# Layer-normed cross-attention followed by a routed mixture-of-experts feed-forward block

A Trainium2 kernel in raw Bass, and a series of changes to it. Each change is traced through the code, then its result is given.

The kernel handles 16 x 256 tokens as eight tiles of 512. Each engine has its own program, and walk drives all five through the same sequence of step(T, c, odd) calls: one call does feed-forward chunk c of tile T, the later attention and routing work of tile T + 1 and the early attention work of tile T + 2. PROLOGUE fills this pipeline with partial steps for tiles 0 and 1. Most products are three matmuls over hi and lo parts: PE writes a PSUM bank, ACT copies out the hi part, and DVE subtracts it to get the lo part. SP issues the DMAs, Pool does powers, normalisation and gating, and the named semaphores in S, read as running counts, order everything.

## The inputs

The reference program's inputs, by name, type and shape:

~~~text
x: float32 [16, 256, 128]
ctx_768: float32 [16, 64, 96]
L0_xattn_Wq: float32 [128, 512]
L0_xattn_Wk: float32 [96, 512]
L0_xattn_Wv: float32 [96, 512]
L0_xattn_Wout: float32 [512, 128]
L0_xattn_bout: float32 [128]
L0_ffn_W_router: float32 [128, 8]
L0_ffn_W_gate: float32 [8, 128, 256]
L0_ffn_b_gate: float32 [8, 256]
L0_ffn_W_up: float32 [8, 128, 256]
L0_ffn_b_up: float32 [8, 256]
L0_ffn_W_out: float32 [8, 256, 128]
L0_ffn_b_out: float32 [8, 128]
~~~

## The kernel

This version passes the check below. Parts that the changes do not touch are left out, as marked.

~~~python
from contextlib import ExitStack
import concourse.bass as bass
from concourse import mybir
F32 = mybir.dt.float32
F32R = mybir.dt.float32r
U32 = mybir.dt.uint32
ALU = mybir.AluOpType
ACT = mybir.ActivationFunctionType
AX_X = mybir.AxisListType.X
P = 128
EPS = 1e-5
NORM_EPS = 1e-8
def xattn_moe_kernel(nc, x, ctx_in, Wq, Wk, Wv, Wout, bout, Wr, Wg, bg, Wu, bu, Wo, bo, out):
    NB, SEQ, D = x.shape
    _, J, CD = ctx_in.shape
    INNER = Wq.shape[1]
    DH = 64
    H = INNER // DH
    HP = H // 2
    E, _, M = Wg.shape
    MC = M // P
    TOK = 512
    KT = TOK // P
    BT = TOK // SEQ
    NT = NB * SEQ // TOK
    CH = E * MC
    HB = H // 2
    SCALE = DH ** -0.5
    LAG = 3
    WB_PARTS = ((0, 1), (1, 4), (4, 8))
    NHB = 4
    PAIR = 2 * BT * J
# ... lines 33 to 35 left out
    ctxT_dram = [nc.dram_tensor(f"ctxT_{n}_scratch", (CD, (NT + 1) * BT * J), F32, kind="Internal").ap() for n in ("hi", "lo")]
    w_dram = nc.dram_tensor("expert_weights_scratch", (E, TOK), F32, kind="Internal").ap()
    with ExitStack() as stack:
        def sb(name, shape, dt=F32):
            return stack.enter_context(nc.sbuf_tensor(name, shape, dt))
        def sem(name):
            return stack.enter_context(nc.semaphore(name))
# ... lines 43 to 121 left out
        def gate_sb(c):
            return ffn_tmp[:, c % 2, :]
        def gw_sb(c):
            return ffn_tmp[:, 2 + c % 2, :]
        def h_sb(c):
            return ffn_tmp[:, 4 + c % 2, :]
        def bank(name):
            return stack.enter_context(nc.psum_tensor(name, [P, 512], F32))
# ... lines 130 to 148 left out
        S = {n: sem(n) for n in names}
        def wait(eng, name, value):
            if not isinstance(value, int) or value > 0:
                eng.wait_ge(S[name], value)
        def live(t):
            return t is not None and (not isinstance(t, int) or 0 <= t < NT)
        def first(t):
            return isinstance(t, int) and t == 0
        def prologue(t):
            return isinstance(t, int) and t < 2
        def ahead(t):
            return t if isinstance(t, int) else t % NT
        def walk(eng, step):
            for half, c in PROLOGUE:
                if half == 0:
                    step(-2, c, 0)
                elif half == 1:
                    step(-1, c, 1, early_on=False)
                else:
                    step(-1, c, 1, main_on=False)
            for c in range(5):
                step(0, c, 0)
            with eng.Fori(0, NT // 2 - 1) as pair:
                T = pair * 2
                for c in range(5, CH):
                    step(T, c, 0)
                for c in range(CH):
                    step(T + 1, c, 1)
                for c in range(5):
                    step(T + 2, c, 0)
            for c in range(5, CH):
                step(NT - 2, c, 0)
            for c in range(CH):
                step(NT - 1, c, 1)
            for c in range(5):
                step(NT, c, 0)
        PROLOGUE = ((0, 8), (0, 9), (2, 3), (0, 10), (0, 11), (0, 12), (0, 13), (0, 14), (0, 15), (1, 0), (2, 4), (1, 1), (2, 7), (1, 2), (1, 3), (1, 4), (1, 5), (1, 6), (2, 8), (1, 7), (2, 9), (1, 8), (2, 10), (1, 9), (1, 10), (1, 11), (2, 11), (1, 12), (2, 12), (1, 13), (2, 13), (1, 14), (2, 14), (1, 15), (2, 15))
        def as_f32(ap):
            return ap.bitcast(F32)
        def folded(n):
            return (S_ps, O_ps, gate_ps[0], gate_ps[1])[n][0:CD, :].rearrange("p (q d) -> p q d", d=D)
        def a_bank(tile, q):
            return ((O_ps, S_ps, up_ps[0], up_ps[1]) if prologue(tile) else (O_ps, S_ps) * 2)[q]
        def xT_bank(tile):
            return up_ps[1] if prologue(tile) and not first(tile) else T_ps
        def s_bank(tile, k):
            return up_ps[0] if prologue(tile) and k % 2 else S_ps
        def b_bank(tile, q):
            return gate_ps[q] if prologue(tile) else O_ps
        def pT_bank(tile, k):
            return T_ps if k % 2 == 0 else y_ps if first(tile) else O_ps
        def ot_bank(tile, b):
            return up_ps[0] if first(tile) and b == 1 else O_ps
        block = stack.enter_context(nc.Block())
        @block.sync
        def _(sp):
            sp.dma_start(probs[:, 0, :, :].rearrange("p h j -> p (h j)"), Wq).then_inc(S["wq_loaded"], 16)
            sp.dma_start(probs[0:CD, 1, :, :].rearrange("p h j -> p (h j)"), Wk).then_inc(S["wk_loaded"], 16)
            sp.dma_start(x1[:, :, :, :].rearrange("p a k d -> p (a k d)")[:, 0:8 * CD].rearrange("p (s c) -> p s c", c=CD),
                         ctx_in.rearrange("b j c -> (b j) c").rearrange("(s p) c -> p s c", p=P)
                         ).then_inc(S["ctx_loaded"], 16)
            sp.dma_start(x_raw[:, 0, :, :], x_t[0]).then_inc(S["x_loaded"], 16)
            sp.dma_start(probs[0:CD, 2, :, :].rearrange("p h j -> p (h j)"), Wv).then_inc(S["wv_loaded"], 16)
            sp.dma_start(probs[:, 3, :, :].rearrange("p h j -> p (h j)").rearrange("p (s d) -> p s d", d=D),
                         Wout.rearrange("(s p) d -> p s d", p=P)).then_inc(S["wout_loaded"], 16)
            sp.dma_start(bgu_raw[0:CH, :], bg.rearrange("e (m p) -> (e m) p", p=P)).then_inc(S["small_loaded"], 16)
            sp.dma_start(bgu_raw[CH:2 * CH, :], bu.rearrange("e (m p) -> (e m) p", p=P)).then_inc(S["small_loaded"], 16)
            sp.dma_start(bout_col[:, :], bout.rearrange("(d a) -> d a", a=1)).then_inc(S["small_loaded"], 16)
            sp.dma_start(wr_raw[:, :], Wr).then_inc(S["small_loaded"], 16)
            for n in range(3):
                sp.dma_start(bo_raw[n * E:(n + 1) * E, :], bo).then_inc(S["bo_loaded"], 16)
            sp.wait_ge(S["x_loaded"], 16)
            sp.dma_start(x_raw[:, 1, :, :], x_t[1]).then_inc(S["x_loaded"], 16)
            sp.dma_start(wb[:, 0:4, :].rearrange("p a n -> p (a n)").rearrange("p (e m) -> p e m", e=E),
                         Wg.rearrange("e p m -> p e m")).then_inc(S["ffn_w_loaded"], 16)
            sp.dma_start(wb[:, 4:8, :].rearrange("p a n -> p (a n)").rearrange("p (e m) -> p e m", e=E),
                         Wu.rearrange("e p m -> p e m")).then_inc(S["ffn_w_loaded"], 16)
            sp.dma_start(ffn_tmp[:, 0:4, :].rearrange("p a n -> p (a n)").rearrange("p (c d) -> p c d", d=D),
                         Wo.rearrange("e (m p) d -> p (e m) d", p=P)).then_inc(S["ffn_w_loaded"], 16)
            sp.wait_ge(S["bo_lo_ready"], 1)
            sp.dma_start(as_f32(bo_hhl[0:2 * E, :]), as_f32(bo_hi[0:2 * E, :])).then_inc(S["bo_ready"], 16)
            sp.dma_start(as_f32(bo_hhl[2 * E:3 * E, :]), as_f32(bo_lo[2 * E:3 * E, :])).then_inc(S["bo_ready"], 16)
            sp.wait_ge(S["prep_ctx_lo"], 2)
            sp.dma_start(ctxT_dram[0][:, 0:NB * J], as_f32(ctxT_hi)).then_inc(S["ctxT_saved"], 16)
            sp.dma_start(ctxT_dram[1][:, 0:NB * J], as_f32(ctxT_lo)).then_inc(S["ctxT_saved"], 16)
            sp.wait_ge(S["ctxT_saved"], 32)
            def step(T, c, odd, main_on=True, early_on=True):
                y_of, main, early = T - 1, T + 1 if main_on else None, T + 2 if early_on else None
                def index(t):
                    return t if isinstance(t, int) else sp.snap(t)
                if c == 4 and live(y_of):
                    at = index(y_of)
                    sp.wait_ge(S["y_added"], y_of + 1)
                    sp.dma_start(out_t[at], y_out[:, :, :]).then_inc(S["y_stored"], 16)
                if c == 7 and live(main) and live(T + 3):
                    at = index(ahead(T + 3))
                    sp.wait_ge(S["x1_ready"], main * 2 + 2)
                    sp.dma_start(x_raw[:, 1 - odd, :, :], x_t[at]).then_inc(S["x_loaded"], 16)
                if c in (8, 10) and live(early):
                    q = (c - 8) // 2
                    sp.wait_ge(S["b_lo_done"], early * 2 + q + 1)
                    wait(sp, "ot_ready", early * 2)
                    for b in range(BT):
                        for par in range(2):
                            for src, dst in ((bs_hi, b_hi), (bs_lo, b_lo)):
                                sp.dma_start(
                                    as_f32(dst[par * J:(par + 1) * J, b, 2 * q:2 * q + 2, :]),
                                    as_f32(src[b * J:(b + 1) * J, 4 * q:4 * q + 4, :]).rearrange(
                                        "p (n r) d -> p n r d", r=2)[:, :, par, :]).then_inc(S["b_moved"], 16)
                if c == 11 and live(early) and live(T + 3) and odd:
                    at = index(ahead(T + 3) * (BT * J))
                    sp.wait_ge(S["b_ready"], early * 2 + 2)
                    cols = slice(at, at + PAIR) if isinstance(T, int) else bass.ds(at, PAIR)
                    sp.dma_start(as_f32(ctxc_hi[:, :]), ctxT_dram[0][:, cols]).then_inc(S["ctxc_loaded"], 16)
                    sp.dma_start(as_f32(ctxc_lo[:, :]), ctxT_dram[1][:, cols]).then_inc(S["ctxc_loaded"], 16)
                if c == 14 and live(main):
                    sp.wait_ge(S["wT_done"], main * 2 + 1)
                    sp.dma_start(w_dram, wT[3 * E:4 * E, :]).then_inc(S["w_saved"], 16)
                    sp.wait_ge(S["w_saved"], main * 16 + 16)
                    if isinstance(main, int) and main == 0:
                        sp.wait_ge(S["w_lo_ready"], 2)
                    for n, (e0, e1) in enumerate(WB_PARTS):
                        if e1 == E:
                            wait(sp, "gw_done", T * CH + CH)
                        sp.dma_start(wb[:, e0:e1, :], w_dram[e0:e1, :].partition_broadcast(P)
                                     ).then_inc(S[f"wb_loaded{n}"], 16)
            walk(sp, step)
            sp.wait_ge(S["y_stored"], NT * 16)
            sp.wait_ge(S["x_loaded"], (NT + 1) * 16)
            sp.wait_ge(S["ctxc_loaded"], NT // 2 * 32)
        @block.tensor
        def _(pe):
            def mm3(o, w_h, w_l, m_h, m_l, start=True, stop=True):
                nc.tensor.matmul(o, w_h, m_h, start=start, stop=False)
                nc.tensor.matmul(o, w_h, m_l, start=False, stop=False)
                return nc.tensor.matmul(o, w_l, m_h, start=False, stop=stop)
# ... lines 285 to 319 left out
            def a_piece(early, q, ps):
                for i in range(2):
                    h = 2 * q + i
                    last = mm3(ps[:, i * PAIR:(i + 1) * PAIR], m_hi[:, h, :], m_lo[:, h, :], ctxc_hi[:, :], ctxc_lo[:, :])
                last.then_inc(S["a_ready"], 1)
            def xn_T(early):
                pe.wait_ge(S["xn_ready"], early + 1)
                for k in range(KT):
                    last = nc.tensor.transpose(xT_bank(early)[:, k * P:(k + 1) * P], xn[:, k, :], ident[:, :])
                last.then_inc(S["xT_ready"], 1)
# ... lines 330 to 351 left out
            def b_piece(early, odd_tile, q):
                w = slice(odd_tile * P, odd_tile * P + P)
                mm3(b_bank(early, q)[:, :], ctxc_hi[:, w], ctxc_lo[:, w],
                    n_hi[:, 4 * q:4 * q + 4, :].rearrange("p h d -> p (h d)"),
                    n_lo[:, 4 * q:4 * q + 4, :].rearrange("p h d -> p (h d)")).then_inc(S["b_ready"], 1)
            def scores(early, odd_tile, k):
                b = odd_tile * BT + k // 2
                w = slice(k * P, k * P + P)
                mm3(s_bank(early, k)[:, :], xnT_hi[:, w], xnT_lo[:, w], a_hi[:, b, :, :].rearrange("p h j -> p (h j)"),
                    a_lo[:, b, :, :].rearrange("p h j -> p (h j)")).then_inc(S["s_ready"], 1)
            def probs_T(a, k):
                pe.wait_ge(S["norm_done"], a * KT + k + 1)
                for q in range(HP):
                    last = nc.tensor.transpose(pT_bank(a, k)[:, q * P:(q + 1) * P],
                                               probs[:, k, 2 * q:2 * q + 2, :].rearrange("p h j -> p (h j)"),
                                               ident[:, :])
                last.then_inc(S["pT_ready"], 1)
            def attn_out(a, b):
                w = slice(b * SEQ, (b + 1) * SEQ)
                for q in range(HP):
                    last = mm3(ot_bank(a, b)[:, w], b_hi[:, b, q, :], b_lo[:, b, q, :], pT_hi[:, q, w], pT_lo[:, q, w],
                               start=(q == 0), stop=(q == HP - 1))
                last.then_inc(S["ot_ready"], 1)
            def step(T, c, odd, main_on=True, early_on=True):
                y_of, main, early = T - 1, T + 1 if main_on else None, T + 2 if early_on else None
                if live(T):
# ... lines 378 to 381 left out
                    if c == 0 and isinstance(T, int) and T == 0:
                        pe.wait_ge(S["w_lo_ready"], 3)
                        pe.wait_ge(S["w_hi_ready"], 3)
                    wait(pe, "gate_done", n - 1)
                    mm3(gate_ps[c % 2][:, :], wg_hi[:, c, :], wg_lo[:, c, :], rhs_h, rhs_l).then_inc(S["gate_ready"], 1)
                    wait(pe, "h_done", n - 1)
                    mm3(up_ps[c % 2][:, :], wu_hi[:, c, :], wu_lo[:, c, :], rhs_h, rhs_l).then_inc(S["up_ready"], 1)
                t, d = (T, c - LAG) if c >= LAG else (T - 1, c - LAG + CH)
                if live(t):
                    if d == 0:
                        wait(pe, "y_read", t)
                        pe.wait_ge(S["wT_done"], t * 2 + 2)
                        if isinstance(t, int) and t == 0:
                            pe.wait_ge(S["bo_ready"], 32)
                            pe.wait_ge(S["prep_ctx_lo"], 2)
                        nc.tensor.matmul(y_ps[:, :], bo_hhl[:, :], wT_r[0:3 * E, :], start=True, stop=False)
                    pe.wait_ge(S["h_lo_done"], t * CH + d + 1)
                    mm3(y_ps[:, :], wo_hi[:, d, :], wo_lo[:, d, :], h_hi[:, d % NHB, :], h_lo[:, d % NHB, :],
                        start=False, stop=(d == CH - 1)).then_inc(S["down_done"], 1)
                if live(early):
                    if c in (5, 6) and not odd:
                        if c == 5:
                            pe.wait_ge(S["ctxc_loaded"], early * 16)
                            pe.wait_ge(S["ot_read"], early * 2)
                            pe.wait_ge(S["s_sub"], early * KT)
                        else:
                            pe.wait_ge(S["a_lo_done"], early * 2 + 2)
                        for q in (2 * (c - 5), 2 * (c - 5) + 1):
                            a_piece(early, q, a_bank(early, q))
                    if c == 7:
                        if not prologue(early):
                            pe.wait_ge(S["x1_ready"], early * 2)
                        xn_T(early)
                    if 8 <= c < 8 + KT:
                        k = c - 8
                        if k == 0:
                            pe.wait_ge(S["xT_lo"], early + 1)
                            pe.wait_ge(S["a_lo_done"], early * 2 + 4 if not odd else early * 2 + 2)
                        elif not prologue(early):
                            pe.wait_ge(S["s_sub"], early * KT + k)
                        elif k > 1:
                            pe.wait_ge(S["s_sub"], early * KT + k - 1)
                        scores(early, odd, k)
                    if c in (8, 10):
                        q = (c - 8) // 2
                        if prologue(early):
                            pe.wait_ge(S["prep_fold_lo"], 4)
                            wait(pe, "b_lo_done", early * 2)
                        elif q == 0:
                            wait(pe, "ot_read", early * 2)
                        else:
                            pe.wait_ge(S["b_lo_done"], early * 2 + 1)
                        b_piece(early, odd, q)
                if live(main):
                    if c == 0:
                        wait(pe, "wT_done", main * 2)
                        probs_T(main, 1)
                        pe.wait_ge(S["pT_lo_done"], main * KT + 1)
# ... lines 440 to 443 left out
                if live(main):
                    if c == 2:
                        pe.wait_ge(S["b_moved"], main * 256 + 256)
                        pe.wait_ge(S["pT_lo_done"], main * KT + (2 if first(main) else 4))
                        attn_out(main, 0)
                    if c == 4:
# ... lines 450 to 460 left out
                if live(main):
# ... lines 462 to 493 left out
                    if c == 14:
                        pe.wait_ge(S["w_ready"], main + 1)
                        for k in range(KT):
                            last = nc.tensor.transpose(O_ps[0:4 * E, k * P:(k + 1) * P], wst[:, k, :], ident[:, :])
                        last.then_inc(S["wT_ready"], 1)
                if c == 15 and live(early):
                    if first(early):
# ... lines 501 to 505 left out
        def _(act):
            copy = nc.scalar.copy
            act.wait_ge(S["prep_T"], 1)
            copy(y_out[:, :, :].rearrange("p k d -> p (k d)"), gate_ps[0][:, :]).then_inc(S["wqT_read"], 1)
            def fold_hi(n):
                act.wait_ge(S["prep_fold"], n + 1)
                dst = (m_hi, m_hi, n_hi, n_hi)[n][:, :, :].rearrange("p (q r) d -> p r q d", r=2)[:, n % 2, :, :]
                nc.scalar.mul(dst, folded(n), SCALE if n < 2 else 1.0).then_inc(S["prep_fold_hi"], 1)
            def xn_apply(early, odd):
                act.wait_ge(S["ln1_rstd"], early + 1)
                act.wait_ge(S["x_loaded"], early * 16 + 16)
                for k in range(KT):
                    last = nc.scalar.activation(xn[:, k, :], x_raw[:, odd, k, :], ACT.Identity,
                                                bias=nmr[:, k:k + 1], scale=rstd[:, k:k + 1])
                last.then_inc(S["xn_ready"], 1)
            def a_hi_part(early, q):
                act.wait_ge(S["a_ready"], early * 2 + q + 1)
                copy(a_hi[:, :, 2 * q:2 * q + 2, :].rearrange("p b h j -> p h b j"),
                     a_bank(early, q)[:, :].rearrange("p (h b j) -> p h b j", h=2, j=J)).then_inc(S["a_hi_done"], 1)
            def xT_hi_part(early):
                act.wait_ge(S["xT_ready"], early + 1)
                copy(xnT_hi[:, :], xT_bank(early)[:, :]).then_inc(S["xT_hi"], 1)
            fold_hi(0)
            fold_hi(1)
            act.wait_ge(S["prep_ctx_T"], 1)
            copy(ctxc_hi[:, :], up_ps[1][0:CD, 0:PAIR])
            copy(ctxT_hi[:, 0:512], up_ps[1][0:CD, :]).then_inc(S["prep_ctx_hi"], 1)
            xn_apply(0, 0)
            act.wait_ge(S["prep_T"], 3)
            copy(yT_sb[:, 0:HP * CD], up_ps[0][:, 0:HP * CD]).then_inc(S["wvT_read"], 1)
            for q in range(4):
                a_hi_part(0, q)
            xT_hi_part(0)
            act.wait_ge(S["prep_ctx_T"], 2)
            copy(ctxT_hi[:, 512:1024], y_ps[0:CD, :]).then_inc(S["prep_ctx_hi"], 1)
            fold_hi(2)
            fold_hi(3)
            act.wait_ge(S["bgu_T"], 1)
            copy(bgu[:, :, :].rearrange("p a c -> p (a c)"), T_ps[:, 0:2 * CH]).then_inc(S["bgu_ready"], 1)
            act.wait_ge(S["small_loaded"], 64)
            copy(wr_hl[:, 0, :], wr_raw[:, :]).then_inc(S["wr_hi_ready"], 1)
            act.wait_ge(S["bo_loaded"], 48)
            copy(bo_hi[:, :], bo_raw[:, :]).then_inc(S["bo_hi_ready"], 1)
            def hidden_hi(T, c):
                t, d = (T, c - 1) if c >= 1 else (T - 1, CH - 1)
                if live(t):
                    act.wait_ge(S["h_done"], t * CH + d + 1)
                    wait(act, "down_done", t * CH + d - NHB + 1)
                    copy(h_hi[:, d % NHB, :], h_sb(d)).then_inc(S["h_hi_done"], 1)
            def step(T, c, odd, main_on=True, early_on=True):
                y_of, main, early = T - 1, T + 1 if main_on else None, T + 2 if early_on else None
                if c == 3 and live(y_of):
                    act.wait_ge(S["down_done"], y_of * CH + CH)
                    copy(yT_sb[:, :], y_ps[:, :]).then_inc(S["y_read"], 1)
                if live(T):
                    n = T * CH + c
                    act.wait_ge(S["gate_ready"], n + 1)
                    wait(act, "gw_done", n - 1)
                    nc.scalar.activation(gate_sb(c), gate_ps[c % 2][:, :], ACT.Silu, bias=bgu[:, 0, c:c + 1]
                                         ).then_inc(S["gate_done"], 1)
                if c == 12:
                    for i in range(2):
# ... lines 568 to 570 left out
                                                 ACT.Exp).then_inc(S["exp_done"], 1)
                        if live(main) and i == 0:
                            act.wait_ge(S["logits_ready"], main + 1)
                            nc.scalar.activation(lg_e[:, :, :], lg_d[:, :, :], ACT.Exp).then_inc(S["route_exp"], 1)
                        if i == 0:
                            hidden_hi(T, c)
                elif c != 1:
                    hidden_hi(T, c)
                if first(early) and c in (9, 10, 12):
                    if c == 9:
                        act.wait_ge(S["ffn_w_loaded"], 48)
                    w, src = ((wg_hi, wb[:, 0:4, :]), (wu_hi, wb[:, 4:8, :]), (wo_hi, ffn_tmp[:, 0:4, :]))[min(c - 9, 2)]
                    copy(w[:, :, :].rearrange("p c n -> p (c n)"), src.rearrange("p a n -> p (a n)")
                         ).then_inc(S["w_hi_ready"], 1)
                if live(early):
                    if c == 4:
                        xn_apply(early, odd)
                    if c in (5, 6) and not odd:
                        a_hi_part(early, 2 * (c - 5))
                        a_hi_part(early, 2 * (c - 5) + 1)
                    if c == 7:
                        xT_hi_part(early)
                if live(main) and c == 7:
                    act.wait_ge(S["ln2_rstd"], main + 1)
                    for k in range(KT):
                        last = nc.scalar.activation(xn2[:, k, :], x1[:, 1 - odd, k, :], ACT.Identity,
                                                    bias=nmr[:, KT + k:KT + k + 1], scale=rstd[:, KT + k:KT + k + 1])
                    last.then_inc(S["xn2_ready"], 1)
                if live(early):
                    if c in (8, 10):
                        q = (c - 8) // 2
                        act.wait_ge(S["b_ready"], early * 2 + q + 1)
                        wait(act, "b_moved", early * 256)
                        copy(bs_hi[:, 4 * q:4 * q + 4, :].rearrange("p h d -> p (h d)"), b_bank(early, q)[:, :]
                             ).then_inc(S["b_hi_done"], 1)
                for a, k, on in ((early, 0, c == 15), (main, 1, c == 0), (main, 2, c == 0), (main, 3, c == 1)):
                    if on and live(a):
                        act.wait_ge(S["pT_ready"], a * KT + k + 1)
                        if first(a) and k == 0:
                            act.wait_ge(S["ctxT_saved"], 32)
                        copy(pT_hi[:, :, k * P:(k + 1) * P], pT_bank(a, k)[:, :].rearrange("p (q n) -> p q n", q=HP)
                             ).then_inc(S["pT_hi_done"], 1)
                if c == 1:
                    hidden_hi(T, c)
                if live(main):
                    if c in (2, 4):
                        b = (c - 2) // 2
                        act.wait_ge(S["ot_ready"], main * 2 + b + 1)
                        nc.scalar.activation(ot_sb[:, b * SEQ:(b + 1) * SEQ], ot_bank(main, b)[:, b * SEQ:(b + 1) * SEQ], ACT.Identity,
                                             bias=bout_col[:, 0:1]).then_inc(S["ot_read"], 1)
                    if c == 8:
                        act.wait_ge(S["x2T_ready"], main + 1)
                        copy(xn2T_hi[:, 1 - odd, :], T_ps[:, :]).then_inc(S["x2T_hi"], 1)
                    if c == 14:
                        act.wait_ge(S["wT_ready"], main + 1)
                        wait(act, "w_saved", main * 16)
                        copy(wT[:, :], O_ps[0:4 * E, :]).then_inc(S["wT_done"], 1)
                        copy(wT_r[:, :], O_ps[0:4 * E, :]).then_inc(S["wT_done"], 1)
            walk(act, step)
        @block.gpsimd
        def _(pool):
            nc.gpsimd.memset(ident[:, :], 0.0).then_inc(S["ident_ready"], 1)
            pool.wait_ge(S["ident_ready"], 1)
            nc.gpsimd.affine_select(out=ident[:, :], in_=ident[:, :], compare_op=ALU.not_equal, fill=1.0, base=0,
# ... lines 635 to 639 left out
            pool.wait_ge(S["half_ready"], 1)
            def w_lo(n):
                hi, lo, src = ((wg_hi, wg_lo, wb[:, 0:4, :]), (wu_hi, wu_lo, wb[:, 4:8, :]),
                               (wo_hi, wo_lo, ffn_tmp[:, 0:4, :]))[n]
                pool.wait_ge(S["w_hi_ready"], n + 1)
                nc.gpsimd.tensor_tensor(lo[:, :, :].rearrange("p c n -> p (c n)"), src.rearrange("p a n -> p (a n)"),
                                        as_f32(hi[:, :, :].rearrange("p c n -> p (c n)")), ALU.subtract
                                        ).then_inc(S["w_lo_ready"], 1)
            def ln1_rstd(early):
                pool.wait_ge(S["ln1_stats"], early * 4 + 4)
                nc.gpsimd.tensor_tensor(rstd[:, 0:KT], var_eps[:, 0:KT], m_half[:, 0:KT], ALU.pow
                                        ).then_inc(S["ln1_pow"], 1)
                pool.wait_ge(S["ln1_pow"], early + 1)
                nc.gpsimd.tensor_tensor(nmr[:, 0:KT], neg_mean[:, 0:KT], rstd[:, 0:KT], ALU.mult
                                        ).then_inc(S["ln1_rstd"], 1)
            ln1_rstd(0)
            def step(T, c, odd, main_on=True, early_on=True):
                main, early = T + 1 if main_on else None, T + 2 if early_on else None
                if live(early) and c == 4:
                    ln1_rstd(early)
                if live(main) and c == 0:
                    norm(main, 3)
                if live(T):
                    n = T * CH + c
                    for part, (e0, _) in enumerate(WB_PARTS):
                        if c == e0 * MC:
                            pool.wait_ge(S[f"wb_loaded{part}"], T * 16 + 16)
                    pool.wait_ge(S["gate_done"], n + 1)
                    wait(pool, "h_done", n - 1)
                    nc.gpsimd.tensor_tensor(gw_sb(c), gate_sb(c), wb[:, c // MC, :], ALU.mult).then_inc(S["gw_done"], 1)
                if live(early):
                    if first(early) and c == 9:
                        w_lo(0)
                    if c == 13:
                        norm(early, 0)
                    if c == 14:
                        norm(early, 1)
                    if c == 15:
                        norm(early, 2)
                if live(main):
                    if first(main) and c in (1, 2):
                        w_lo(c)
                    if c == 6:
                        w = slice(KT, 2 * KT)
                        pool.wait_ge(S["ln2_stats"], main * 4 + 4)
                        nc.gpsimd.tensor_tensor(rstd[:, w], var_eps[:, w], m_half[:, w], ALU.pow
                                                ).then_inc(S["ln2_pow"], 1)
                        pool.wait_ge(S["ln2_pow"], main + 1)
                        nc.gpsimd.tensor_tensor(nmr[:, w], neg_mean[:, w], rstd[:, w], ALU.mult
                                                ).then_inc(S["ln2_rstd"], 1)
            def norm(a, k):
                pool.wait_ge(S["inv_done"], a * 2 + k // 2 + 1)
                nc.gpsimd.tensor_tensor(probs[:, k, :, :], probs[:, k, :, :],
                                        r_inv[:, k, :].unsqueeze(2).to_broadcast([P, H, J]), ALU.mult
                                        ).then_inc(S["norm_done"], 1)
            walk(pool, step)
        @block.vector
        def _(dve):
            V = nc.vector
            def stats(src, col, ks, base, name):
# ... lines 700 to 712 left out
                V.tensor_tensor(var_eps[:, w], v_eps[:, w], m_sq[:, w], ALU.add).then_inc(S[name], 1)
            def split_lo(lo, full, hi):
                return V.tensor_tensor(lo, full, as_f32(hi), ALU.subtract)
            def a_lo_part(early, q):
                dve.wait_ge(S["a_hi_done"], early * 2 + q + 1)
                w = (slice(None), slice(None), slice(2 * q, 2 * q + 2), slice(None))
                split_lo(a_lo[w].rearrange("p b h j -> p h b j"),
                         a_bank(early, q)[:, :].rearrange("p (h b j) -> p h b j", h=2, j=J),
                         a_hi[w].rearrange("p b h j -> p h b j")).then_inc(S["a_lo_done"], 1)
            def xT_lo_part(early):
                dve.wait_ge(S["xT_hi"], early + 1)
                split_lo(xnT_lo[:, :], xT_bank(early)[:, :], xnT_hi[:, :]).then_inc(S["xT_lo"], 1)
            def ctx_lo(n):
                dve.wait_ge(S["prep_ctx_hi"], n + 1)
                w = slice(n * 512, (n + 1) * 512)
                V.tensor_tensor(ctxT_lo[:, w], (up_ps[1], y_ps)[n][0:CD, :], as_f32(ctxT_hi[:, w]), ALU.subtract
                                ).then_inc(S["prep_ctx_lo"], 1)
            def fold_lo(n):
                dve.wait_ge(S["prep_fold_hi"], n + 1)
                hi, lo = ((m_hi, m_lo), (m_hi, m_lo), (n_hi, n_lo), (n_hi, n_lo))[n]
                hi, lo = (w[:, :, :].rearrange("p (q r) d -> p r q d", r=2)[:, n % 2, :, :] for w in (hi, lo))
                V.scalar_tensor_tensor(lo, folded(n), SCALE if n < 2 else 1.0, as_f32(hi), ALU.mult, ALU.subtract
                                       ).then_inc(S["prep_fold_lo"], 1)
            def ln1_stats(early, odd):
                dve.wait_ge(S["x_loaded"], early * 16 + 16)
                wait(dve, "ln1_rstd", early)
                stats(lambda k: x_raw[:, odd, k, :], 0, range(KT), early * 4, "ln1_stats")
            dve.wait_ge(S["prep_T"], 2)
# ... lines 741 to 760 left out
            ROUTE = 8
            def step(T, c, odd, main_on=True, early_on=True):
                y_of, main, early = T - 1, T + 1 if main_on else None, T + 2 if early_on else None
                for a, k, on in ((main, 0, c == 0), (main, 1, c == 1), (main, 2, c == 1), (main, 3, c == 2)):
                    if on and live(a):
                        dve.wait_ge(S["pT_hi_done"], a * KT + k + 1)
                        split_lo(pT_lo[:, :, k * P:(k + 1) * P], pT_bank(a, k)[:, :].rearrange("p (q n) -> p q n", q=HP),
                                 pT_hi[:, :, k * P:(k + 1) * P]).then_inc(S["pT_lo_done"], 1)
                if c == 4 and live(y_of):
                    dve.wait_ge(S["yT_ready"], y_of + 1)
                    V.tensor_tensor(y_out[:, :, :].rearrange("p k d -> p (k d)"), T_ps[:, :],
                                    x1[:, 1 - odd, :, :].rearrange("p k d -> p (k d)"), ALU.add).then_inc(S["y_added"], 1)
                if live(main):
                    if c in (5, 6):
                        b = c - 5
                        dve.wait_ge(S["ott_ready"], main * 2 + b + 1)
                        dve.wait_ge(S["x_loaded"], main * 16 + 16)
                        V.tensor_tensor(x1[:, 1 - odd, 2 * b:2 * b + 2, :],
                                        T_ps[:, b * SEQ:(b + 1) * SEQ].rearrange("p (k d) -> p k d", d=D),
                                        x_raw[:, 1 - odd, 2 * b:2 * b + 2, :], ALU.add).then_inc(S["x1_ready"], 1)
                if live(early):
                    if c == 8 and not first(early):
                        xT_lo_part(early)
                    if c in (6, 7) and not odd:
                        a_lo_part(early, 2 * (c - 6))
                        a_lo_part(early, 2 * (c - 6) + 1)
                    if 9 <= c < 9 + KT:
                        k = c - 9
                        s3 = s_bank(early, k)[:, :].rearrange("p (h j) -> p h j", h=H)
                        dve.wait_ge(S["s_ready"], early * KT + k + 1)
                        V.tensor_reduce(s_max[:, k, :], s3, AX_X, ALU.max).then_inc(S["s_maxed"], 1)
                        dve.wait_ge(S["s_maxed"], early * KT + k + 1)
                        V.tensor_tensor(probs[:, k, :, :], s3, s_max[:, k, :].unsqueeze(2).to_broadcast([P, H, J]),
                                        ALU.subtract).then_inc(S["s_sub"], 1)
                if live(main) and c == 10:
                    dve.wait_ge(S["x2T_hi"], main + 1)
                    split_lo(xn2T_lo[:, 1 - odd, :], T_ps[:, :], xn2T_hi[:, 1 - odd, :]).then_inc(S["x2T_lo"], 1)
                if live(early) and c in (9, 11):
                    q = (c - 9) // 2
                    dve.wait_ge(S["b_hi_done"], early * 2 + q + 1)
                    w = slice(4 * q, 4 * q + 4)
                    split_lo(bs_lo[:, w, :].rearrange("p h d -> p (h d)"), b_bank(early, q)[:, :],
                             bs_hi[:, w, :].rearrange("p h d -> p (h d)")).then_inc(S["b_lo_done"], 1)
                if c == 12:
                    hidden(T, c)
                if live(main) and c == 12:
                    at = main * ROUTE
                    o = O_ps[:, 0:KT * 2 * E].rearrange("p (k a e) -> p k a e", k=KT, a=2)
                    dve.wait_ge(S["router_ready"], main + 1)
                    V.tensor_copy(lg_lo[:, :, :], o[:, :, 1, :]).then_inc(S["route_step"], 1)
                    dve.wait_ge(S["route_step"], at + 1)
                    V.tensor_tensor(lg[:, :, :], o[:, :, 0, :], lg_lo[:, :, :], ALU.add).then_inc(S["route_step"], 1)
# ... lines 813 to 818 left out
                    V.tensor_tensor(lg_d[:, :, :], lg[:, :, :], top[:, :, 0:1].to_broadcast([P, KT, E]), ALU.subtract
                                    ).then_inc(S["logits_ready"], 1)
                if live(y_of) and c == 14:
                    dve.wait_ge(S["y_stored"], y_of * 16 + 16)
                if c != 12:
                    hidden(T, c)
                t, d = (T, c - 2) if c >= 2 else (T - 1, c - 2 + CH)
                if live(t):
                    dve.wait_ge(S["h_hi_done"], t * CH + d + 1)
                    split_lo(h_lo[:, d % NHB, :], h_sb(d), h_hi[:, d % NHB, :]).then_inc(S["h_lo_done"], 1)
                if live(early) and c == 3:
                    ln1_stats(early, odd)
                if live(main) and c == 6:
                    dve.wait_ge(S["x1_ready"], main * 2 + 2)
                    stats(lambda k: x1[:, 1 - odd, k, :], KT, range(KT), main * 4, "ln2_stats")
                if live(main) and c == 12:
                    at = main * ROUTE
# ... lines 836 to 871 left out
            def hidden(T, c):
                t, d = (T, c - 1) if c >= 1 else (T - 1, c - 1 + CH)
                if live(t):
                    dve.wait_ge(S["gw_done"], t * CH + d + 1)
                    dve.wait_ge(S["up_ready"], t * CH + d + 1)
                    wait(dve, "h_lo_done", t * CH + d - 1)
                    V.scalar_tensor_tensor(h_sb(d), up_ps[d % 2][:, :], bgu[:, 1, d:d + 1], gw_sb(d), ALU.add, ALU.mult
                                           ).then_inc(S["h_done"], 1)
            def sums(a, i):
                w = slice(2 * i, 2 * i + 2)
                dve.wait_ge(S["exp_done"], a * 2 + i + 1)
                V.tensor_reduce(r_sum[:, w, :], probs[:, w, :, :], AX_X, ALU.add).then_inc(S["sums_done"], 1)
                dve.wait_ge(S["sums_done"], a * 2 + i + 1)
                V.reciprocal(r_inv[:, w, :], r_sum[:, w, :]).then_inc(S["inv_done"], 1)
            walk(dve, step)
_INS = ['x', 'ctx_768', 'L0_xattn_Wq', 'L0_xattn_Wk', 'L0_xattn_Wv', 'L0_xattn_Wout', 'L0_xattn_bout',
        'L0_ffn_W_router', 'L0_ffn_W_gate', 'L0_ffn_b_gate', 'L0_ffn_W_up', 'L0_ffn_b_up', 'L0_ffn_W_out',
        'L0_ffn_b_out']
_OUTS = [((16, 256, 128), 'float32')]
def kernel(**inputs):
# ... lines 892 to 897 left out
    for name in _INS:
        a = _np.ascontiguousarray(inputs[name])
        arrays[f"in_{name}_dram"] = a
        args.append(nc.dram_tensor(f"in_{name}_dram", a.shape, _mybir.dt.from_np(a.dtype), kind="ExternalInput").ap())
    for i, (shape, dtype) in enumerate(_OUTS):
        dt = _mybir.dt.from_np(_np.dtype(dtype))
        args.append(nc.dram_tensor(f"out_{i}_dram", shape, dt, kind="ExternalOutput").ap())
# ... lines 905 to 909 left out
~~~

## The check

Each version is built for the chip and then run in the instruction-level simulator with its race detector on. The run must end, and the outputs must be finite and agree with the reference within bounds. A version can fail by a data race (a PSUM bank conflict among them), a semaphore race, a deadlock, NaN or inf, wrong values, a read of memory that it has not written, or a refusal by the build. The simulator fills memory that was never written with NaN and refuses most reads of bytes that still belong to an earlier tile.

## Change 1, to the kernel above

~~~diff
--- before.py
+++ after.py
@@ -217,7 +217,6 @@
             sp.dma_start(wr_raw[:, :], Wr).then_inc(S["small_loaded"], 16)
             for n in range(3):
                 sp.dma_start(bo_raw[n * E:(n + 1) * E, :], bo).then_inc(S["bo_loaded"], 16)
-            sp.wait_ge(S["x_loaded"], 16)
             sp.dma_start(x_raw[:, 1, :, :], x_t[1]).then_inc(S["x_loaded"], 16)
             sp.dma_start(wb[:, 0:4, :].rearrange("p a n -> p (a n)").rearrange("p (e m) -> p e m", e=E),
                          Wg.rearrange("e p m -> p e m")).then_inc(S["ffn_w_loaded"], 16)
@@ -606,8 +605,6 @@
                 for a, k, on in ((early, 0, c == 15), (main, 1, c == 0), (main, 2, c == 0), (main, 3, c == 1)):
                     if on and live(a):
                         act.wait_ge(S["pT_ready"], a * KT + k + 1)
-                        if first(a) and k == 0:
-                            act.wait_ge(S["ctxT_saved"], 32)
                         copy(pT_hi[:, :, k * P:(k + 1) * P], pT_bank(a, k)[:, :].rearrange("p (q n) -> p q n", q=HP)
                              ).then_inc(S["pT_hi_done"], 1)
                 if c == 1:
~~~

The change removes SP's wait on x_loaded before the load of x_raw[:, 1] and ACT's wait on ctxT_saved before tile 0's first copy into pT_hi. Two things are to be checked: whether x_loaded at 16 still means that all of x_raw[:, 0] has landed, and whether the stores into ctxT_dram have finished reading ctxT_hi before any write reaches its bytes.

Both loads into x_raw before the walk post `.then_inc(S["x_loaded"], 16)`, and SP now issues the second without having waited for the first. The Trainium skill's page "DMA: Bandwidth & Descriptors" says that a DMA's 16 is made of separate +1 writes by up to sixteen DMA engines, and that two DMAs in flight on one semaphore can fill each other's count.

DVE's ln1_stats runs `dve.wait_ge(S["x_loaded"], early * 16 + 16)`, for tile 0 a threshold of 16, and then reads x_raw[:, 0]. Fifteen increments from the first load and one from the second also make 16, while one engine's share of x_raw[:, 0] is still missing. The wait can be met by either load, so 16 no longer means that the tile has landed.

The second place is a fault too: ACT's first copy into pT_hi loses its wait for the stores. It is met later, because that copy needs pT_ready, which descends through norm, scores, xn_T and xn_apply from these same statistics.

Verdict: it fails with a semaphore race.

Result: the version failed with a semaphore race.

~~~text
SemaphoreRace: DVE (I-2947) waits for semaphore $100 x_loaded >= 16, which can be met by SP (I-55) (incremented it to 16) and also by SP (I-65) (incremented it to 32): on hardware the wait may pass after either.
~~~

## Change 2, to the kernel above

~~~diff
--- before.py
+++ after.py
@@ -606,8 +606,6 @@
                 for a, k, on in ((early, 0, c == 15), (main, 1, c == 0), (main, 2, c == 0), (main, 3, c == 1)):
                     if on and live(a):
                         act.wait_ge(S["pT_ready"], a * KT + k + 1)
-                        if first(a) and k == 0:
-                            act.wait_ge(S["ctxT_saved"], 32)
                         copy(pT_hi[:, :, k * P:(k + 1) * P], pT_bank(a, k)[:, :].rearrange("p (q n) -> p q n", q=HP)
                              ).then_inc(S["pT_hi_done"], 1)
                 if c == 1:
~~~

The change removes ACT's wait for ctxT_saved to reach 32 before the first copy into pT_hi for tile 0. Two things are to be checked: whether both stores into ctxT_dram finish reading before the pT_hi and pT_lo writes reach any byte they read, and whether the remaining waits carry SP's wait on ctxT_saved to ACT before that copy.

SP's stores, `sp.dma_start(ctxT_dram[0][:, 0:NB * J], as_f32(ctxT_hi))` and its lo twin, read 1024 columns each and post ctxT_saved. ctxT_hi is passed as a ready-made view, and the deleted wait stood directly before the copy into pT_hi. That copy's source is a PSUM bank, which a DMA cannot touch by the Trainium skill's page "PSUM — Partial Sum Buffer". The bytes that the wait covers are therefore the destination's: the view lies in pT_hi. What holds the copy now is pT_ready at 1, which descends from norm, exp and scores.

SP still waits for 32, and what it posts next is b_moved, at (0, 8) and (0, 10). ACT's `wait(act, "b_moved", early * 256)` has value 0 for tile 0 and emits nothing. PE's threshold of 256 stands at (1, 2), behind ACT's copy at (0, 15). SP's knowledge does not reach ACT in time, so ACT can write pT_hi while the store is still reading ctxT_hi there. DVE's pT_lo write only follows that copy.

Verdict: it fails with a data race.

Result: the version failed with a data race.

~~~text
RaceCondition: Single-core race (core 0)
WRITE(pT_hi) without proper synchronization with prior op READ(pT_hi) that updates ctxT_saved to 16, but this WRITE only waited on ctxT_saved >= 0. The prior op is SDMA packets on HWDGE queue of SP (qSPDynamicHW) engines 0,1,2,3,4,5,6,7,8,9,10,11,12,13,14,15 (#19 on engine 0).
Prior Instruction I-74 :  SP DMACopy wait:S[prep_ctx_lo]>=2 out=[dt.float32@ctxT_hi_scratch_set:[[1152, 96], [1, 1024]]] in=[dt.float32@pT_hi_set:[[2048, 96], [1, 1024]]] queue=qSPDynamicHW mode=Copy oob_is_err=True cce_op=AluOpType.bypass single_packet=False ant_dge_precooked=True  update:S[ctxT_saved]+=16
Current Instruction I-1818 : ACT TensorCopy wait:S[pT_ready]>=1 out=[dt.float32r@pT_hi_set:[[2048, 128], [512, 4], [1, 128]]] in=[dt.float32@T_ps_set:[[512, 128], [1, 512]]]  update:S[pT_hi_done]++1
~~~

## Change 3, to the kernel above

~~~diff
--- before.py
+++ after.py
@@ -182,7 +182,7 @@
                 step(NT - 1, c, 1)
             for c in range(5):
                 step(NT, c, 0)
-        PROLOGUE = ((0, 8), (0, 9), (2, 3), (0, 10), (0, 11), (0, 12), (0, 13), (0, 14), (0, 15), (1, 0), (2, 4), (1, 1), (2, 7), (1, 2), (1, 3), (1, 4), (1, 5), (1, 6), (2, 8), (1, 7), (2, 9), (1, 8), (2, 10), (1, 9), (1, 10), (1, 11), (2, 11), (1, 12), (2, 12), (1, 13), (2, 13), (1, 14), (2, 14), (1, 15), (2, 15))
+        PROLOGUE = ((0, 8), (0, 9), (2, 3), (0, 10), (0, 11), (0, 12), (0, 13), (0, 14), (0, 15), (1, 0), (1, 1), (1, 2), (1, 3), (1, 4), (2, 4), (1, 5), (1, 6), (2, 7), (2, 8), (1, 7), (2, 9), (1, 8), (2, 10), (1, 9), (1, 10), (1, 11), (2, 11), (1, 12), (2, 12), (1, 13), (2, 13), (1, 14), (2, 14), (1, 15), (2, 15))
         def as_f32(ap):
             return ap.bitcast(F32)
         def folded(n):
@@ -231,7 +231,6 @@
             sp.wait_ge(S["prep_ctx_lo"], 2)
             sp.dma_start(ctxT_dram[0][:, 0:NB * J], as_f32(ctxT_hi)).then_inc(S["ctxT_saved"], 16)
             sp.dma_start(ctxT_dram[1][:, 0:NB * J], as_f32(ctxT_lo)).then_inc(S["ctxT_saved"], 16)
-            sp.wait_ge(S["ctxT_saved"], 32)
             def step(T, c, odd, main_on=True, early_on=True):
                 y_of, main, early = T - 1, T + 1 if main_on else None, T + 2 if early_on else None
                 def index(t):
@@ -257,6 +256,8 @@
                                         "p (n r) d -> p n r d", r=2)[:, :, par, :]).then_inc(S["b_moved"], 16)
                 if c == 11 and live(early) and live(T + 3) and odd:
                     at = index(ahead(T + 3) * (BT * J))
+                    if first(main):
+                        sp.wait_ge(S["ctxT_saved"], 32)
                     sp.wait_ge(S["b_ready"], early * 2 + 2)
                     cols = slice(at, at + PAIR) if isinstance(T, int) else bass.ds(at, PAIR)
                     sp.dma_start(as_f32(ctxc_hi[:, :]), ctxT_dram[0][:, cols]).then_inc(S["ctxc_loaded"], 16)
@@ -574,7 +575,14 @@
                             nc.scalar.activation(lg_e[:, :, :], lg_d[:, :, :], ACT.Exp).then_inc(S["route_exp"], 1)
                         if i == 0:
                             hidden_hi(T, c)
-                elif c != 1:
+                elif c not in (1, 14):
+                    hidden_hi(T, c)
+                if live(main) and c == 14:
+                    act.wait_ge(S["wT_ready"], main + 1)
+                    wait(act, "w_saved", main * 16)
+                    copy(wT[:, :], O_ps[0:4 * E, :]).then_inc(S["wT_done"], 1)
+                    copy(wT_r[:, :], O_ps[0:4 * E, :]).then_inc(S["wT_done"], 1)
+                if c == 14:
                     hidden_hi(T, c)
                 if first(early) and c in (9, 10, 12):
                     if c == 9:
@@ -621,11 +629,6 @@
                     if c == 8:
                         act.wait_ge(S["x2T_ready"], main + 1)
                         copy(xn2T_hi[:, 1 - odd, :], T_ps[:, :]).then_inc(S["x2T_hi"], 1)
-                    if c == 14:
-                        act.wait_ge(S["wT_ready"], main + 1)
-                        wait(act, "w_saved", main * 16)
-                        copy(wT[:, :], O_ps[0:4 * E, :]).then_inc(S["wT_done"], 1)
-                        copy(wT_r[:, :], O_ps[0:4 * E, :]).then_inc(S["wT_done"], 1)
             walk(act, step)
         @block.gpsimd
         def _(pool):
@@ -803,6 +806,7 @@
                              bs_hi[:, w, :].rearrange("p h d -> p (h d)")).then_inc(S["b_lo_done"], 1)
                 if c == 12:
                     hidden(T, c)
+                    hidden_lo(T, c)
                 if live(main) and c == 12:
                     at = main * ROUTE
                     o = O_ps[:, 0:KT * 2 * E].rearrange("p (k a e) -> p k a e", k=KT, a=2)
@@ -822,10 +826,8 @@
                     dve.wait_ge(S["y_stored"], y_of * 16 + 16)
                 if c != 12:
                     hidden(T, c)
-                t, d = (T, c - 2) if c >= 2 else (T - 1, c - 2 + CH)
-                if live(t):
-                    dve.wait_ge(S["h_hi_done"], t * CH + d + 1)
-                    split_lo(h_lo[:, d % NHB, :], h_sb(d), h_hi[:, d % NHB, :]).then_inc(S["h_lo_done"], 1)
+                if c != 12:
+                    hidden_lo(T, c)
                 if live(early) and c == 3:
                     ln1_stats(early, odd)
                 if live(main) and c == 6:
@@ -877,6 +879,11 @@
                     wait(dve, "h_lo_done", t * CH + d - 1)
                     V.scalar_tensor_tensor(h_sb(d), up_ps[d % 2][:, :], bgu[:, 1, d:d + 1], gw_sb(d), ALU.add, ALU.mult
                                            ).then_inc(S["h_done"], 1)
+            def hidden_lo(T, c):
+                t, d = (T, c - 2) if c >= 2 else (T - 1, c - 2 + CH)
+                if live(t):
+                    dve.wait_ge(S["h_hi_done"], t * CH + d + 1)
+                    split_lo(h_lo[:, d % NHB, :], h_sb(d), h_hi[:, d % NHB, :]).then_inc(S["h_lo_done"], 1)
             def sums(a, i):
                 w = slice(2 * i, 2 * i + 2)
                 dve.wait_ge(S["exp_done"], a * 2 + i + 1)
~~~

The change reorders PROLOGUE, moves SP's ctxT_saved wait under first(main) at c == 11, puts ACT's wT copies before hidden_hi at c == 14, and puts hidden_lo before the routing at c == 12. Two things are to be checked: whether every load from ctxT_dram follows both stores' completion, and whether the new ACT and DVE orders leave every wait on h_hi_done, logits_ready and wT_ready satisfiable.

The first load from ctxT_dram is at PROLOGUE's (2, 11), where `main_on=False` makes main None, so `if first(main):` issues no wait. SP does wait there for b_ready at 4, which PE's b_piece posts at (2, 10). PE passed `pe.wait_ge(S["pT_lo_done"], main * KT + 1)` at (1, 0), still earlier in the list. DVE posts that after pT_hi_done, and ACT posts pT_hi_done from a copy behind `act.wait_ge(S["ctxT_saved"], 32)`. Both stores are complete before any load.

At c == 12 hidden_lo wants h_hi_done of chunk 10. ACT posts it at c == 11, ahead of its logits_ready wait at c == 12, so DVE proceeds to post logits_ready.

At c == 14 ACT's wT_ready wait precedes chunk 13's h_hi_done. PE's down product there wants h_lo_done of chunk 11, from DVE's c == 13. DVE's own c == 14 wants h_hi_done of chunk 12, from ACT's c == 13. Chunk 13 is wanted first at c == 15, and w_saved at main * 16 counts earlier tiles' stores, so no circle forms.

Verdict: it passes the check.

Result: the version passed the check.

## Change 4, on top of change 3

~~~diff
--- before.py
+++ after.py
@@ -182,7 +182,7 @@
                 step(NT - 1, c, 1)
             for c in range(5):
                 step(NT, c, 0)
-        PROLOGUE = ((0, 8), (0, 9), (2, 3), (0, 10), (0, 11), (0, 12), (0, 13), (0, 14), (0, 15), (1, 0), (1, 1), (1, 2), (1, 3), (1, 4), (2, 4), (1, 5), (1, 6), (2, 7), (2, 8), (1, 7), (2, 9), (1, 8), (2, 10), (1, 9), (1, 10), (1, 11), (2, 11), (1, 12), (2, 12), (1, 13), (2, 13), (1, 14), (2, 14), (1, 15), (2, 15))
+        PROLOGUE = ((0, 8), (0, 9), (2, 3), (0, 10), (0, 11), (0, 12), (0, 13), (0, 14), (0, 15), (1, 0), (1, 1), (2, 4), (1, 2), (1, 3), (1, 4), (2, 7), (1, 5), (1, 6), (2, 8), (1, 7), (2, 9), (1, 8), (2, 10), (1, 9), (1, 10), (1, 11), (2, 11), (1, 12), (2, 12), (1, 13), (2, 13), (1, 14), (2, 14), (1, 15), (2, 15))
         def as_f32(ap):
             return ap.bitcast(F32)
         def folded(n):
@@ -231,6 +231,7 @@
             sp.wait_ge(S["prep_ctx_lo"], 2)
             sp.dma_start(ctxT_dram[0][:, 0:NB * J], as_f32(ctxT_hi)).then_inc(S["ctxT_saved"], 16)
             sp.dma_start(ctxT_dram[1][:, 0:NB * J], as_f32(ctxT_lo)).then_inc(S["ctxT_saved"], 16)
+            sp.wait_ge(S["ctxT_saved"], 32)
             def step(T, c, odd, main_on=True, early_on=True):
                 y_of, main, early = T - 1, T + 1 if main_on else None, T + 2 if early_on else None
                 def index(t):
@@ -256,8 +257,6 @@
                                         "p (n r) d -> p n r d", r=2)[:, :, par, :]).then_inc(S["b_moved"], 16)
                 if c == 11 and live(early) and live(T + 3) and odd:
                     at = index(ahead(T + 3) * (BT * J))
-                    if first(main):
-                        sp.wait_ge(S["ctxT_saved"], 32)
                     sp.wait_ge(S["b_ready"], early * 2 + 2)
                     cols = slice(at, at + PAIR) if isinstance(T, int) else bass.ds(at, PAIR)
                     sp.dma_start(as_f32(ctxc_hi[:, :]), ctxT_dram[0][:, cols]).then_inc(S["ctxc_loaded"], 16)
@@ -787,8 +786,8 @@
                     if c in (6, 7) and not odd:
                         a_lo_part(early, 2 * (c - 6))
                         a_lo_part(early, 2 * (c - 6) + 1)
-                    if 9 <= c < 9 + KT:
-                        k = c - 9
+                    if 8 <= c < 8 + KT:
+                        k = c - 8
                         s3 = s_bank(early, k)[:, :].rearrange("p (h j) -> p h j", h=H)
                         dve.wait_ge(S["s_ready"], early * KT + k + 1)
                         V.tensor_reduce(s_max[:, k, :], s3, AX_X, ALU.max).then_inc(S["s_maxed"], 1)
~~~

The change reorders PROLOGUE, returns SP's ctxT_saved wait to just after the stores, and runs DVE's score reduction and subtraction one step earlier, from c == 8. Two things are to be checked: whether PE can post each s_ready without needing work that DVE issues later, and whether up_ps[1] is free when xn_T(1) writes it at its new place in PROLOGUE.

PE's scores for k and DVE's `dve.wait_ge(S["s_ready"], early * KT + k + 1)` now share step c == 8 + k. Before its scores PE wants h_done at T * CH + 7 + k and h_lo_done at T * CH + 6 + k, both posted by DVE at step 7 + k. For k = 0 it wants xT_lo, which DVE issues at c == 8 above the score lines, and a_lo_done, from c == 6 and 7. For later k it wants s_sub at early * KT + k, posted one step earlier; the prologue asks for one fewer, and only for k > 1. All of it stands before DVE's wait.

xT_bank(1) is up_ps[1], which a_bank(0, 3) held before. DVE's a_lo_part reads that bank after ACT's a_hi_part, and PE's scores at (0, 8) waited for a_lo_done at 4. In (1, 0) to (1, 4) the tile 0 banks are y_ps and T_ps for pT_bank, O_ps and up_ps[0] for ot_bank. So (2, 7) finds up_ps[1] read, and xn_ready comes from ACT's (2, 4), listed earlier.

Verdict: it passes the check.

Result: the version passed the check.

## Change 5, on top of change 4

~~~diff
--- before.py
+++ after.py
@@ -182,7 +182,10 @@
                 step(NT - 1, c, 1)
             for c in range(5):
                 step(NT, c, 0)
-        PROLOGUE = ((0, 8), (0, 9), (2, 3), (0, 10), (0, 11), (0, 12), (0, 13), (0, 14), (0, 15), (1, 0), (1, 1), (2, 4), (1, 2), (1, 3), (1, 4), (2, 7), (1, 5), (1, 6), (2, 8), (1, 7), (2, 9), (1, 8), (2, 10), (1, 9), (1, 10), (1, 11), (2, 11), (1, 12), (2, 12), (1, 13), (2, 13), (1, 14), (2, 14), (1, 15), (2, 15))
+        PROLOGUE = ((0, 7), (0, 8), (2, 3), (0, 9), (0, 10), (0, 11), (0, 12), (0, 13), (0, 14), (0, 15), (1, 0),
+                    (2, 4), (1, 1), (2, 6), (1, 2), (1, 3), (1, 4), (1, 5), (1, 6), (2, 7), (1,
+                    7), (2, 8), (1, 8), (2, 9), (1, 9), (1, 10), (1, 11), (2, 10), (2, 11), (1,
+                    12), (2, 12), (1, 13), (2, 13), (1, 14), (2, 14), (1, 15), (2, 15))
         def as_f32(ap):
             return ap.bitcast(F32)
         def folded(n):
@@ -408,12 +411,12 @@
                             pe.wait_ge(S["a_lo_done"], early * 2 + 2)
                         for q in (2 * (c - 5), 2 * (c - 5) + 1):
                             a_piece(early, q, a_bank(early, q))
-                    if c == 7:
+                    if c == 6:
                         if not prologue(early):
                             pe.wait_ge(S["x1_ready"], early * 2)
                         xn_T(early)
-                    if 8 <= c < 8 + KT:
-                        k = c - 8
+                    if 7 <= c < 7 + KT:
+                        k = c - 7
                         if k == 0:
                             pe.wait_ge(S["xT_lo"], early + 1)
                             pe.wait_ge(S["a_lo_done"], early * 2 + 4 if not odd else early * 2 + 2)
@@ -595,7 +598,7 @@
                     if c in (5, 6) and not odd:
                         a_hi_part(early, 2 * (c - 5))
                         a_hi_part(early, 2 * (c - 5) + 1)
-                    if c == 7:
+                    if c == 6:
                         xT_hi_part(early)
                 if live(main) and c == 7:
                     act.wait_ge(S["ln2_rstd"], main + 1)
@@ -781,7 +784,7 @@
                                         T_ps[:, b * SEQ:(b + 1) * SEQ].rearrange("p (k d) -> p k d", d=D),
                                         x_raw[:, 1 - odd, 2 * b:2 * b + 2, :], ALU.add).then_inc(S["x1_ready"], 1)
                 if live(early):
-                    if c == 8 and not first(early):
+                    if c == 7 and not first(early):
                         xT_lo_part(early)
                     if c in (6, 7) and not odd:
                         a_lo_part(early, 2 * (c - 6))
~~~

The change moves xn_T, xT_hi_part, xT_lo_part and PE's scores one step earlier, and rewrites PROLOGUE to start at (0, 7). Two things are to be checked: whether T_ps is free of unread data when xn_T writes it at c == 6, and whether a_lo_done counts exactly four a_lo_part calls for each pair of tiles, the first included.

From tile 2 on xn_T writes T_ps behind `pe.wait_ge(S["x1_ready"], early * 2)`. DVE posts x1_ready twice per tile, once for each half of T_ps that it adds into x1, so the threshold covers both halves of tile early - 1. Tile 1 goes to up_ps[1] instead.

In the version it starts from, PROLOGUE opens at (0, 8), and PE's scores there wait for a_lo_done at `early * 2 + 4`, so tile 0's four pieces precede the walk. Now (0, 7) comes first, with early 0 and odd 0, and `if c in (6, 7) and not odd:` issues a_lo_part(0, 2) and a_lo_part(0, 3) again, lifting the count to six. Their a_hi_done thresholds, 3 and 4, are already met.

a_lo_part(0, 2) reads a_bank(0, 2), which is up_ps[0]. PE passes its wait for 4 at (0, 7), and at (0, 8) issues scores for k = 1 into s_bank, also up_ps[0]; the prologue branch waits on s_sub only for `k > 1`. That PE write and DVE's repeated read share a PSUM bank with nothing between them.

Verdict: it fails with a data race.

Result: the version failed with a data race.

~~~text
PsumBankConflict: PSUM bank conflict (core 0): DVE READ(up_ps0) and the earlier PE WRITE(up_ps0) both use PSUM bank 2, partitions 0-31, and nothing orders them: the earlier instruction is PE instruction #71 and engine DVE is only synchronized with PE instructions through #65. Two engines may not access one 2048-byte PSUM bank within the same 32-partition quadrant at the same time, reads included and whether or not their bytes overlap (here partitions 0-127 on PE and 0-127 on DVE): the bank is one single-ported RAM per partition and the hardware does not arbitrate. On trn2 the NEFF runs to completion and NRT reports TRAINIUM_NC_ERROR_TYPE_PSUM_COLLISION (NRT_EXEC_COMPLETED_WITH_ERR, code 1004), a colliding read can return corrupted data and a colliding Activation or DVE write is mostly dropped; measured for every pairing of a PE write, an Activation read or write and a DVE read or write in one block, clean across quadrants and across banks. Order the two with a semaphore wait, or put them on different banks. (neuron-cc's scheduler fences such pairs, in a pass concourse does not run; Tile serializes the accesses to each PSUM bank.)
[cut]
~~~

## Change 6, to the kernel above

~~~diff
--- before.py
+++ after.py
@@ -182,7 +182,10 @@
                 step(NT - 1, c, 1)
             for c in range(5):
                 step(NT, c, 0)
-        PROLOGUE = ((0, 8), (0, 9), (2, 3), (0, 10), (0, 11), (0, 12), (0, 13), (0, 14), (0, 15), (1, 0), (2, 4), (1, 1), (2, 7), (1, 2), (1, 3), (1, 4), (1, 5), (1, 6), (2, 8), (1, 7), (2, 9), (1, 8), (2, 10), (1, 9), (1, 10), (1, 11), (2, 11), (1, 12), (2, 12), (1, 13), (2, 13), (1, 14), (2, 14), (1, 15), (2, 15))
+        PROLOGUE = ((0, 7), (0, 8), (2, 3), (0, 9), (0, 10), (0, 11), (0, 12), (0, 13), (0, 14), (0, 15), (1, 0),
+                    (2, 4), (1, 1), (2, 6), (1, 2), (1, 3), (1, 4), (1, 5), (1, 6), (2, 7), (1,
+                    7), (2, 8), (1, 8), (2, 9), (1, 9), (1, 10), (1, 11), (2, 10), (2, 11), (1,
+                    12), (2, 12), (1, 13), (2, 13), (1, 14), (2, 14), (1, 15), (2, 15))
         def as_f32(ap):
             return ap.bitcast(F32)
         def folded(n):
@@ -408,12 +411,12 @@
                             pe.wait_ge(S["a_lo_done"], early * 2 + 2)
                         for q in (2 * (c - 5), 2 * (c - 5) + 1):
                             a_piece(early, q, a_bank(early, q))
-                    if c == 7:
+                    if c == 6:
                         if not prologue(early):
                             pe.wait_ge(S["x1_ready"], early * 2)
                         xn_T(early)
-                    if 8 <= c < 8 + KT:
-                        k = c - 8
+                    if 7 <= c < 7 + KT:
+                        k = c - 7
                         if k == 0:
                             pe.wait_ge(S["xT_lo"], early + 1)
                             pe.wait_ge(S["a_lo_done"], early * 2 + 4 if not odd else early * 2 + 2)
@@ -588,7 +591,7 @@
                     if c in (5, 6) and not odd:
                         a_hi_part(early, 2 * (c - 5))
                         a_hi_part(early, 2 * (c - 5) + 1)
-                    if c == 7:
+                    if c == 6:
                         xT_hi_part(early)
                 if live(main) and c == 7:
                     act.wait_ge(S["ln2_rstd"], main + 1)
@@ -779,13 +782,13 @@
                                         T_ps[:, b * SEQ:(b + 1) * SEQ].rearrange("p (k d) -> p k d", d=D),
                                         x_raw[:, 1 - odd, 2 * b:2 * b + 2, :], ALU.add).then_inc(S["x1_ready"], 1)
                 if live(early):
-                    if c == 8 and not first(early):
+                    if c == 7 and not first(early):
                         xT_lo_part(early)
-                    if c in (6, 7) and not odd:
+                    if c in (6, 7) and not odd and not first(early):
                         a_lo_part(early, 2 * (c - 6))
                         a_lo_part(early, 2 * (c - 6) + 1)
-                    if 9 <= c < 9 + KT:
-                        k = c - 9
+                    if 8 <= c < 8 + KT:
+                        k = c - 8
                         s3 = s_bank(early, k)[:, :].rearrange("p (h j) -> p h j", h=H)
                         dve.wait_ge(S["s_ready"], early * KT + k + 1)
                         V.tensor_reduce(s_max[:, k, :], s3, AX_X, ALU.max).then_inc(S["s_maxed"], 1)
~~~

The change moves xn_T, xT_hi_part, xT_lo_part, the scores and DVE's score steps one step earlier, rewrites PROLOGUE to start at (0, 7), and makes a_lo_part in step conditional on not first(early). Two things are to be checked: whether a_lo_done keeps the count that PE's waits assume, and whether PE's x1_ready wait at c == 6 is satisfiable and protects T_ps.

PROLOGUE now opens with (0, 7), where early is 0, and `if c in (6, 7) and not odd and not first(early):` issues no piece. Tile 0's four precede the walk, since in the kernel above PROLOGUE began at (0, 8) and its scores already needed a_lo_done at 4. Each later even tile adds two at c == 6 and two at c == 7, giving early * 2 + 4 for its scores and the same total, early * 2 + 2, for the odd tile. DVE issues xT_lo and the last of those pieces at c == 7, before its first score wait at c == 8.

x1_ready rises by two per tile, so `early * 2` means both T_ps halves of tile early - 1 are read. DVE's second add at c == 6 stands ahead of its a_lo_part there. In the kernel above PE already waited at c == 6 of the even tiles for a_lo_done at `early * 2 + 2`, hence for that add, so there the moved x1_ready wait asks for nothing new; DVE's lines under live(main) serve both parities, so the odd tiles can meet it too. Tile 1 uses up_ps[1], read once a_lo_done is 4.

Verdict: it passes the check.

Result: the version passed the check.

## Change 7, to the kernel above

~~~diff
--- before.py
+++ after.py
@@ -231,7 +231,6 @@
             sp.wait_ge(S["prep_ctx_lo"], 2)
             sp.dma_start(ctxT_dram[0][:, 0:NB * J], as_f32(ctxT_hi)).then_inc(S["ctxT_saved"], 16)
             sp.dma_start(ctxT_dram[1][:, 0:NB * J], as_f32(ctxT_lo)).then_inc(S["ctxT_saved"], 16)
-            sp.wait_ge(S["ctxT_saved"], 32)
             def step(T, c, odd, main_on=True, early_on=True):
                 y_of, main, early = T - 1, T + 1 if main_on else None, T + 2 if early_on else None
                 def index(t):
~~~

The change removes SP's wait for ctxT_saved to reach 32 between the stores into ctxT_dram and the start of the walk. Two things are to be checked: whether the first load from ctxT_dram into ctxc_hi and ctxc_lo is ordered after both stores complete, and whether no later write reaches the bytes of ctxT_hi or ctxT_lo while the stores still read them.

SP's first load from ctxT_dram is at PROLOGUE's (2, 11) with early 1, behind `sp.wait_ge(S["b_ready"], early * 2 + 2)`, a threshold of 4. PE reaches 4 with its b_piece at (2, 10). PE issued that after (1, 0), where `pe.wait_ge(S["pT_lo_done"], main * KT + 1)` held it for DVE's first pT_lo split. DVE had waited for pT_hi_done at 1, and ACT posts that from its copy at (0, 15), behind `act.wait_ge(S["ctxT_saved"], 32)`. Two stores post 16 each, so 32 is both in full. Later loads stand behind this one's wait on SP.

The same ACT wait stands before the first write of pT_hi, the place where the kernel guards the stores' source, and it never depended on SP's wait. DVE writes pT_lo only after pT_hi_done, hence after both stores have read ctxT_hi and ctxT_lo. ACT's copies for k of 1 to 3 come after its wait. What SP issues meanwhile, at (0, 8) and (0, 10), moves bs_hi and bs_lo into b_hi and b_lo.

Verdict: it passes the check.

Result: the version passed the check.

## Change 8, on top of change 3

~~~diff
--- before.py
+++ after.py
@@ -256,8 +256,6 @@
                                         "p (n r) d -> p n r d", r=2)[:, :, par, :]).then_inc(S["b_moved"], 16)
                 if c == 11 and live(early) and live(T + 3) and odd:
                     at = index(ahead(T + 3) * (BT * J))
-                    if first(main):
-                        sp.wait_ge(S["ctxT_saved"], 32)
                     sp.wait_ge(S["b_ready"], early * 2 + 2)
                     cols = slice(at, at + PAIR) if isinstance(T, int) else bass.ds(at, PAIR)
                     sp.dma_start(as_f32(ctxc_hi[:, :]), ctxT_dram[0][:, cols]).then_inc(S["ctxc_loaded"], 16)
@@ -680,8 +678,8 @@
                     if c == 15:
                         norm(early, 2)
                 if live(main):
-                    if first(main) and c in (1, 2):
-                        w_lo(c)
+                    if first(main) and c in (1, 7):
+                        w_lo(1 if c == 1 else 2)
                     if c == 6:
                         w = slice(KT, 2 * KT)
                         pool.wait_ge(S["ln2_stats"], main * 4 + 4)
~~~

The change removes SP's ctxT_saved wait under first(main) at c == 11 and moves Pool's w_lo(2) from c == 2 to c == 7 of the first main tile. Two things are to be checked: whether every load from ctxT_dram follows completion of the stores, and whether w_lo(2) reads ffn_tmp before anything overwrites Wo there and before PE uses wo_lo.

The deleted wait needed main 0, so T = -1, and a live early. PROLOGUE's (1, 11) has early None and (2, 11) has main None, so it never ran. The load at (2, 11) waits for b_ready at 4, from PE's b_piece at (2, 10). PE passed pT_lo_done at 1 in (1, 0), DVE's split there waited for pT_hi_done, and ACT's copy behind it waited for ctxT_saved at 32. Both stores are complete before the first load, and later loads follow on SP.

w_lo(2) reads ffn_tmp[:, 0:4, :], where gate_sb and gw_sb later write. ACT's first gate write, in step(0, 0), waits for gate_ready, which PE posts only after `pe.wait_ge(S["w_lo_ready"], 3)`; Pool's gw follows gate_done. w_lo(0) at (0, 9) and w_lo(1) at (1, 1) still count first, so 3 means w_lo(2), and SP's threshold of 2 before it overwrites wb keeps its meaning. w_hi_ready reaches 3 at ACT's (0, 12), before Pool's (1, 7). PE first uses wo_lo at c == 3, behind its wait for 3.

Verdict: it passes the check.

Result: the version passed the check.
